# A change to a kernel

A Trainium2 kernel in raw Bass. Each change is traced through the code before it is run; then its result is given, and at the end why.

## The inputs

The reference program's inputs, by name, type and shape:

~~~text
x: float32 [512, 768]
src: int32 [8704]
dst: int32 [8704]
edge_type_3: int32 [8704]
edge_type_4: int32 [8704]
L0_gnn_W1: float32 [768, 6144]
L0_gnn_a_src1: float32 [8, 768]
L0_gnn_a_dst1: float32 [8, 768]
L0_gnn_b1: float32 [6144]
L0_gnn_W2: float32 [6144, 768]
L0_gnn_a_src2: float32 [1, 768]
L0_gnn_a_dst2: float32 [1, 768]
L0_gnn_b2: float32 [768]
L1_gnn_W1: float32 [3, 768, 768]
L1_gnn_q1: float32 [768, 4]
L1_gnn_k1: float32 [768, 4]
L1_gnn_b1: float32 [768]
L1_gnn_W2: float32 [3, 768, 768]
L1_gnn_q2: float32 [768, 1]
L1_gnn_k2: float32 [768, 1]
L1_gnn_b2: float32 [768]
L2_gnn_W1: float32 [4, 768, 768]
L2_gnn_root1: float32 [768, 768]
L2_gnn_b1: float32 [768]
L2_gnn_W2: float32 [4, 768, 768]
L2_gnn_root2: float32 [768, 768]
L2_gnn_b2: float32 [768]
L2_gnn_W3: float32 [4, 768, 768]
L2_gnn_root3: float32 [768, 768]
L2_gnn_b3: float32 [768]
L3_gnn_W1: float32 [768, 768]
L3_gnn_b1: float32 [768]
L3_gnn_W2: float32 [768, 768]
L3_gnn_b2: float32 [768]
~~~

## The kernel

This version passes the check below. Parts that the changes do not touch are left out, as marked.

~~~python
from contextlib import ExitStack
import concourse.bass as bass
import numpy as np
from concourse import mybir
F32 = mybir.dt.float32
F32R = mybir.dt.float32r
BF16 = mybir.dt.bfloat16
F16 = mybir.dt.float16
I16 = mybir.dt.int16
I32 = mybir.dt.int32
ALU = mybir.AluOpType
ACT = mybir.ActivationFunctionType
P = 128
N = 512
D = 768
E = 8704
NB = N // P
KB = D // P
HW = D // 2
HEADS0 = 8
HEADS1 = 4
REL3 = 3
REL4 = 4
CH = E // P
NEG = -1.0e30
EPS_SOFTMAX = 1e-16
EPS_NORM = 1e-5
SLOPE = 0.2
GROUPS = [(0, 24), (24, 46), (46, CH)]
PACK = 2.0 ** -12
SHIFT = -0.375
ROUND = 1.5 * 2.0 ** 23
PAIRS = [(1, 0, 1, 0, 1), (1, 2, 3, 2, 3), (0, 0, 1, 4, 5)]
SLOT3 = 4
TOTAL = 7
BIG = 4096.0
def count_edges(nc, edges, counts, masks, flag):
    with ExitStack() as ctx:
        def sb(name, shape, dt):
            return ctx.enter_context(nc.sbuf_tensor(name, shape, dt))
        def sem(name):
            return ctx.enter_context(nc.semaphore(name))
        edge_i = sb("edge_i", [P, 4, CH], I32)
        edge_f = sb("edge_f", [P, 4, CH], F32)
        first = sb("first", [P, CH], F32)
        weight = sb("weight", [P, len(PAIRS), CH], F32)
        node_i = sb("node_i", [P, N], I32)
        node_f = sb("node_f", [P, N], F16)
        src_hot = sb("src_hot", [P, 2, N], BF16)
        dst_hot = sb("dst_hot", [P, 2, N], BF16)
        packed = sb("packed", [P, NB, N], F32)
        whole = sb("whole", [P, NB, N], F32)
        sum_a = sb("sum_a", [P, NB, N], F32)
        sum_b = sb("sum_b", [P, NB, N], F32)
        total = sb("total", [P, NB, N], F32)
        rel_a = sb("rel_a", [P, NB, N], F32)
        rel_b = sb("rel_b", [P, NB, N], F32)
        rel_c = sb("rel_c", [P, NB, N], F32)
        out16 = sb("out16", [P, 2, NB, N], I16)
        mask = sb("mask", [P, 4, NB, N], BF16)
        most = sb("most", [P, 1], F32)
        most_row = sb("most_row", [1, 1], F32)
        flag_i = sb("flag_i", [1, 1], I32)
        ident = sb("ident_c", [P, P], F32)
        ps = ctx.enter_context(nc.psum_tensor("count_ps", [P, 2, NB, N], F32))
        edges_in = sem("edges_in")
        setup = sem("setup")
        iota_done = sem("iota_done")
        ident_done = sem("ident_done")
        hot_ready = sem("hot_ready")
        hot_used = sem("hot_used")
        tile_read = sem("tile_read")
        unpack = sem("unpack")
        unpacked = sem("unpacked")
        out16_ready = sem("out16_ready")
        stored = sem("stored")
        all_done = sem("all_done")
        turned = sem("turned")
        mask_read = sem("mask_read")
        most_ready = sem("most_ready")
        flag_ready = sem("flag_ready")
        chunk_end = []
        for pair in range(len(PAIRS)):
            for lo, hi in GROUPS:
                chunk_end.append(CH * pair + hi)
        block = ctx.enter_context(nc.Block())
        @block.sync
        def _(sp):
            sp.dma_start(edge_i[:], edges).then_inc(edges_in, 16)
            done = 0
            for pair, (_, _, _, slot_a, slot_b) in enumerate(PAIRS):
                for half, slot in enumerate((slot_a, slot_b)):
                    done += 1
                    sp.wait_ge(out16_ready, done)
                    sp.dma_start(counts[slot], out16[:, half]).then_inc(stored, 16)
            for half, slot in enumerate((SLOT3 + 2, TOTAL)):
                done += 1
                sp.wait_ge(out16_ready, done)
                sp.dma_start(counts[slot], out16[:, half]).then_inc(stored, 16)
            for r in range(4):
                sp.wait_ge(mask_read, NB * (r + 1))
                sp.dma_start(masks[r], mask[:, r]).then_inc(stored, 16)
            sp.wait_ge(flag_ready, 1)
            sp.dma_start(flag, flag_i[:]).then_inc(stored, 16)
            sp.wait_ge(stored, 16 * (done + 5))
        @block.gpsimd
        def _(pool):
            nc.gpsimd.iota(node_i[:], pattern=[[1, N]], base=0, channel_multiplier=0).then_inc(iota_done, 1)
            nc.gpsimd.memset(ident[:], 0.0).then_inc(unpack, 1)
            pool.wait_ge(unpack, 1)
            nc.gpsimd.affine_select(out=ident[:], in_=ident[:], compare_op=ALU.not_equal, fill=1.0, base=0,
                                    pattern=[[-1, P]], channel_multiplier=1).then_inc(ident_done, 1)
            steps = [1]
            def step(ins):
                steps[0] += 1
                ins.then_inc(unpack, 1)
                pool.wait_ge(unpack, steps[0])
            group = 0
            for pair in range(len(PAIRS)):
                for g in range(len(GROUPS)):
                    group += 1
                    pool.wait_ge(tile_read, NB * group)
                    step(nc.gpsimd.tensor_scalar(whole[:], packed[:], ROUND, -ROUND, ALU.add, ALU.add))
                    if g == 0:
                        step(nc.gpsimd.tensor_tensor(sum_a[:], packed[:], whole[:], ALU.subtract))
                        nc.gpsimd.tensor_copy(sum_b[:], whole[:]).then_inc(unpacked, 1)
                        pool.wait_ge(unpacked, group)
                    else:
                        step(nc.gpsimd.tensor_tensor(packed[:], packed[:], whole[:], ALU.subtract))
                        step(nc.gpsimd.tensor_tensor(sum_b[:], sum_b[:], whole[:], ALU.add))
                        nc.gpsimd.tensor_tensor(sum_a[:], sum_a[:], packed[:], ALU.add).then_inc(unpacked, 1)
                        pool.wait_ge(unpacked, group)
                keep_a, keep_b = (rel_a, rel_b) if pair == 2 else (sum_a, sum_b)
                step(nc.gpsimd.tensor_scalar(keep_a[:], sum_a[:], -SHIFT * len(GROUPS), 1.0 / PACK, ALU.add, ALU.mult))
                if pair == 2:
                    step(nc.gpsimd.tensor_copy(rel_b[:], sum_b[:]))
                if pair:
                    pool.wait_ge(stored, 32 * pair)
                nc.gpsimd.tensor_copy(out16[:, 0], keep_a[:]).then_inc(out16_ready, 1)
                nc.gpsimd.tensor_copy(out16[:, 1], keep_b[:]).then_inc(out16_ready, 1)
                if pair == 0:
                    step(nc.gpsimd.tensor_tensor(total[:], sum_a[:], sum_b[:], ALU.add))
                elif pair == 1:
                    step(nc.gpsimd.tensor_tensor(total[:], total[:], sum_a[:], ALU.add))
                    step(nc.gpsimd.tensor_tensor(total[:], total[:], sum_b[:], ALU.add))
            step(nc.gpsimd.tensor_tensor(rel_c[:], total[:], rel_a[:], ALU.subtract))
            step(nc.gpsimd.tensor_tensor(rel_c[:], rel_c[:], rel_b[:], ALU.subtract))
            pool.wait_ge(stored, 32 * len(PAIRS))
            nc.gpsimd.tensor_copy(out16[:, 0], rel_c[:]).then_inc(out16_ready, 1)
            nc.gpsimd.tensor_copy(out16[:, 1], total[:]).then_inc(out16_ready, 1)
        @block.scalar
        def _(act):
            for group, end in enumerate(chunk_end):
                act.wait_ge(hot_used, end)
                if group:
                    act.wait_ge(unpacked, group)
                for m in range(NB):
                    nc.scalar.activation(packed[:, m], ps[:, group % 2, m], ACT.Copy, bias=SHIFT).then_inc(tile_read, 1)
        @block.vector
        def _(dve):
            n = [0]
            def step(ins):
                n[0] += 1
                ins.then_inc(setup, 1)
                dve.wait_ge(setup, n[0])
            dve.wait_ge(iota_done, 1)
            nc.vector.tensor_copy(node_f[:], node_i[:]).then_inc(setup, 1)
            n[0] += 1
            dve.wait_ge(edges_in, 16)
            step(nc.vector.tensor_copy(edge_f[:], edge_i[:]))
            for pair, (kinds, type_a, type_b, _, _) in enumerate(PAIRS):
                kind = edge_f[:, 2 + kinds, :]
                step(nc.vector.tensor_scalar(first[:], kind, float(type_a), PACK, ALU.is_equal, ALU.mult))
                step(nc.vector.scalar_tensor_tensor(weight[:, pair, :], kind, float(type_b), first[:],
                                                    ALU.is_equal, ALU.add))
            def one_hot(chunk, pair, c, half):
                nc.vector.tensor_scalar(src_hot[:, half], node_f[:], edge_f[:, 0, bass.ds(c, 1)], None, ALU.is_equal)
                nc.vector.tensor_scalar(dst_hot[:, half], node_f[:], edge_f[:, 1, bass.ds(c, 1)],
                                        weight[:, pair, bass.ds(c, 1)], ALU.is_equal, ALU.mult).then_inc(hot_ready, 1)
            for pair in range(len(PAIRS)):
                for g, (lo, hi) in enumerate(GROUPS):
                    start = lo
                    if pair == 0 and g == 0:
                        one_hot(0, pair, 0, 0)
                        one_hot(1, pair, 1, 1)
                        start = 2
                    with dve.Fori(0, (hi - start) // 2) as i:
                        c = i * 2 + start
                        for half in range(2):
                            dve.wait_ge(hot_used, c + (CH * pair + half - 1))
                            one_hot(c, pair, c + half, half)
            dve.wait_ge(out16_ready, 8)
            nc.vector.tensor_reduce(most[:], total[:], mybir.AxisListType.XY, ALU.max).then_inc(most_ready, 1)
            for t in range(4 * NB):
                dve.wait_ge(turned, t + 1)
                nc.vector.tensor_scalar(mask[:, t // NB, t % NB], ps[:, 0, t % NB], 0.0, NEG,
                                        ALU.is_equal, ALU.mult).then_inc(mask_read, 1)
            dve.wait_ge(turned, 4 * NB + 1)
            step(nc.vector.tensor_reduce(most_row[:], ps[0:1, 1, 0, 0:P], mybir.AxisListType.X, ALU.max))
            nc.vector.tensor_scalar(flag_i[:], most_row[:], BIG, None, ALU.is_ge).then_inc(flag_ready, 1)
        @block.tensor
        def _(pe):
            group = 0
            for pair in range(len(PAIRS)):
                for lo, hi in GROUPS:
                    bank = group % 2
                    if group >= 2:
                        pe.wait_ge(tile_read, NB * (group - 1))
                    def chunk(number, half, first, last):
                        pe.wait_ge(hot_ready, number + 1)
                        for m in range(NB):
                            mm = nc.tensor.matmul(ps[:, bank, m], src_hot[:, half, m * P:(m + 1) * P],
                                                  dst_hot[:, half], start=first, stop=last, skip_group_check=True)
                        mm.then_inc(hot_used, 1)
                    base = CH * pair
                    chunk(base + lo, 0, True, False)
                    chunk(base + lo + 1, 1, False, False)
                    with pe.Fori(0, (hi - lo - 4) // 2) as i:
                        c = i * 2 + (lo + 2)
                        chunk(c + base, 0, False, False)
                        chunk(c + (base + 1), 1, False, False)
                    chunk(base + hi - 2, 0, False, False)
                    chunk(base + hi - 1, 1, False, True)
                    group += 1
            pe.wait_ge(out16_ready, 8)
            pe.wait_ge(ident_done, 1)
            pe.wait_ge(tile_read, NB * group)
            for t, table in enumerate((total, rel_a, rel_b, rel_c)):
                for m in range(NB):
                    if t:
                        pe.wait_ge(mask_read, NB * (t - 1) + m + 1)
                    for s in range(NB):
                        mm = nc.tensor.transpose(ps[:, 0, m, s * P:(s + 1) * P], table[:, s, m * P:(m + 1) * P], ident[:])
                    mm.then_inc(turned, 1)
            pe.wait_ge(most_ready, 1)
            nc.tensor.transpose(ps[0:1, 1, 0, 0:P], most[:], ident[:]).then_inc(turned, 1)
WEIGHT_BLOCKS = 2 * HEADS0 + 2 * REL3 + 3 * (REL4 + 1) + 2
NORM_AT = (1, 2, 5, 7)
B_ROW_AT = (1, 2, 5, 7)
SD_AT = (1, 2, 3, 5)
HEAD_STEPS = 39
PIECES = [(0, slice(0, P)), (1, slice(0, 64)), (1, slice(64, P)), (2, slice(0, P)),
          (3, slice(0, P)), (4, slice(0, 64)), (4, slice(64, P)), (5, slice(0, P))]
def graph_layers(nc, x, weights, attn0, attn1, attn2, bias_cols, bias_rows, counts, masks, flag, kept, out):
    PASSES = 2 * WEIGHT_BLOCKS
    with ExitStack() as ctx:
        def sb(name, shape, dt):
            return ctx.enter_context(nc.sbuf_tensor(name, shape, dt))
        def sem(name):
            return ctx.enter_context(nc.semaphore(name))
# ... lines 251 to 257 left out
        mask = sb("edge_mask", [P, NB, N], BF16)
# ... lines 259 to 264 left out
        ident = sb("ident", [P, P], F32)
# ... lines 266 to 297 left out
        ps = ctx.enter_context(nc.psum_tensor("ps", [P, 8, N], F32))
# ... lines 299 to 341 left out
        step = sem("step")
# ... lines 343 to 350 left out
        @block.sync
        def _(sp):
            for p in range(3):
                sp.dma_start(w_raw[:, p], weights[0, p]).then_inc(raw_in[p], 16)
            with sp.Fori(1, PASSES) as j:
                for p in range(3):
                    sp.wait_ge(w_low, j * 3 + (p - 2))
                    sp.dma_start(w_raw[:, p], weights[bass.ds(j, 1), p]).then_inc(raw_in[p], 16)
        @block.gpsimd
        def _(pool):
            nc.gpsimd.memset(ident[:], 0.0).then_inc(consts, 1)
            nc.gpsimd.memset(ones_f, 1.0).then_inc(consts, 1)
            pool.wait_ge(consts, 2)
            nc.gpsimd.affine_select(out=ident[:], in_=ident[:], compare_op=ALU.not_equal, fill=1.0, base=0,
                                    pattern=[[-1, P]], channel_multiplier=1).then_inc(consts, 1)
            with pool.Fori(0, PASSES // 2) as i:
                for slot in range(2):
                    for p in range(3):
                        pool.wait_ge(w_high, i * 6 + (3 * slot + p + 1))
                        nc.gpsimd.tensor_tensor(w_pair[:, slot, 1, 2 * p:2 * p + 2, :], w_raw[:, p],
                                                w_pair[:, slot, 0, 2 * p:2 * p + 2, :].bitcast(F32),
                                                ALU.subtract).then_inc(w_low, 1)
        @block.tensor
        def _(pe):
            def product(j, m, left, free, value):
                pe.wait_ge(free, value)
                for k in range(KB):
                    if m == 0 and k % 2 == 0:
                        pe.wait_ge(w_low, j * 3 + (k // 2 + 1))
                    for a, b in ((0, 0), (0, 1), (1, 0)):
                        mm = nc.tensor.matmul(ps[:, m, 0:HW], left[:, a, k, m * P:(m + 1) * P], w_pair[:, slot_of[0], b, k, :],
                                              start=(k == 0 and a + b == 0), stop=(k == KB - 1 and a == 1))
                mm.then_inc(prod_done, 1)
            slot_of = [0]
            def turn_small(table, width):
                for m in range(NB):
                    mm = nc.tensor.transpose(ps[0:width, 6, m * P:(m + 1) * P], table[:, m, :], ident[:])
                mm.then_inc(misc_done, 1)
            def spread_source():
                nc.tensor.matmul(ps[:, 7, :], ones[0:2, :], q_rows[0:2, :], start=True, stop=True).then_inc(misc_done, 1)
            def spread_uv():
                nc.tensor.matmul(ps[:, 7, :], pick[:, 0, :], q_rows[:], start=True, stop=True)
                nc.tensor.matmul(ps[:, 6, :], pick[:, 1, :], q_rows[:], start=True, stop=True).then_inc(misc_done, 1)
            def turn(count):
                for f in range(KB):
                    if f >= 2:
                        pe.wait_ge(turn_lo, count + f - 1)
                    for m in range(NB):
                        mm = nc.tensor.transpose(ps[:, 4 + f % 2, m * P:(m + 1) * P], acc[:, m, f * P:(f + 1) * P], ident[:])
                    mm.then_inc(turn_done, 1)
            pe.wait_ge(consts, 5)
            pe.wait_ge(small_in, 32)
# ... lines 403 to 405 left out
            def head(h, parity, j_rows, j_out, with_next, with_last):
# ... lines 407 to 446 left out
                for s in range(NB):
                    for a in range(2):
                        mm = nc.tensor.matmul(ps[:, 6, :], ones[:], prob[:, a, s, :], start=(s + a == 0), stop=(s + a == NB))
                mm.then_inc(misc_done, 1)
                pe.wait_ge(rows_ready, h * 8 + 8)
                for f in range(KB):
                    if with_last or f >= 2:
                        pe.wait_ge(agg_read, h * 6 + (f - 1))
                    for s in range(NB):
                        for a, b in ((0, 0), (0, 1), (1, 0)):
                            mm = nc.tensor.matmul(ps[:, 4 + f % 2, :], rows[parity][:, a, s, f * P:(f + 1) * P], prob[:, b, s, :],
                                                  start=(s + a + b == 0), stop=(s == NB - 1 and a == 1))
                    mm.then_inc(agg_done, 1)
            def out_product(x_head, j, before):
                pe.wait_ge(x_lo, x_head * 10 + 10)
# ... lines 462 to 490 left out
            def row_sums(source, weights_of, first_sem, first_value, units):
                for m in range(NB):
                    for s in range(NB):
                        for a in range(2):
                            mm = nc.tensor.matmul(ps[:, 5, 2 * m:2 * m + 2], weights_of[:, a, s, m * P:(m + 1) * P], ones[:, 0:2],
                                                  start=(s + a == 0), stop=(s + a == NB))
                mm.then_inc(misc_done, 1)
                for u in range(8):
                    n, m = u // 4, u % 4
# ... lines 500 to 503 left out
                    for s in range(NB):
                        for a, b in ((0, 0), (0, 1), (1, 0)):
                            mm = nc.tensor.matmul(ps[:, m, 0:HW], weights_of[:, a, s, m * P:(m + 1) * P],
                                                  source[:, b, s, n * HW:(n + 1) * HW],
                                                  start=(s + a + b == 0), stop=(s == NB - 1 and a == 1))
                    mm.then_inc(row_done, 1)
            pe.wait_ge(x_lo, 84)
            pe.wait_ge(rows_split, NB)
# ... lines 512 to 514 left out
            def max_round(kc_count, q_count, part):
                if part == 0:
                    pe.wait_ge(kc_ready, kc_count)
                    turn_small(kc, 2)
                else:
                    pe.wait_ge(q_ready, q_count)
                    spread_source()
# ... lines 522 to 541 left out
            for g in range(REL3 * HEADS1):
# ... lines 543 to 551 left out
                for s in range(NB):
# ... lines 553 to 560 left out
                    for c in range(2):
                        f = chunk0 + c
                        for a, b in ((0, 0), (0, 1), (1, 0)):
                            mm = nc.tensor.matmul(ps[:, 2 * (h % 2) + c, :], rows[r][:, a, s, f * P:(f + 1) * P], prob[:, b, s, :],
                                                  start=(begin and a + b == 0), stop=(end and a == 1))
                    mm.then_inc(p_used, 1)
            pe.wait_ge(x_lo, 140)
            for r in range(REL3):
# ... lines 569 to 579 left out
            def uv_round(r, x_count):
                pe.wait_ge(uv_ready, 11)
                pe.wait_ge(vb_ready, 21 + r)
                turn_small(uvc[:, r, 0], 4)
                pe.wait_ge(q_ready, 46 + r)
                pe.wait_ge(x_pre, x_count)
                spread_uv()
# ... lines 587 to 599 left out
            turn(2 * KB)
            def edge_sums(number, cnt):
                pe.wait_ge(cnt_lo, cnt)
                for f in range(KB):
# ... lines 604 to 612 left out
                    for s in range(NB):
                        for a in range(2):
                            if s + a:
                                mm = nc.tensor.matmul(bank, rows[0][:, a, s, f * P:(f + 1) * P], prob[:, 0, s, :],
                                                      start=False, stop=(s + a == NB))
                    mm.then_inc(edge_done, 1)
            def degrees(spread_only):
                for s in range(NB):
                    for a in range(2):
                        mm = nc.tensor.matmul(ps[:, 6, :], ones[:], prob[:, a, s, :], start=(s + a == 0), stop=(s + a == NB))
                if not spread_only:
                    for m in range(NB):
                        for s in range(NB):
                            for a in range(2):
                                mm = nc.tensor.matmul(ps[:, 7, 2 * m:2 * m + 2], prob[:, a, s, m * P:(m + 1) * P], ones[:, 0:2],
                                                      start=(s + a == 0), stop=(s + a == NB))
                mm.then_inc(misc_done, 1)
            def layer_product(j, left, added):
                for u in range(8):
                    n, m = u // 4, u % 4
                    slot_of[0] = n
                    product(j + n, m, left, acc_added, added + 4 * n - 4 + m + 1)
# ... lines 635 to 668 left out
        def _(act):
            def copy(dst, src):
                return nc.scalar.activation(dst, src, ACT.Copy)
            def split_high(j, slot, wait=True):
                for p in range(3):
                    act.wait_ge(raw_in[p], j * 16 + 16)
                    if p == 0 and wait:
                        act.wait_ge(prod_done, j * 4 - 4)
                    copy(w_pair[:, slot, 0, 2 * p:2 * p + 2, :], w_raw[:, p]).then_inc(w_high, 1)
            def copy_tile(j, m, q, first=False):
                act.wait_ge(prod_done, j * 4 + (m + 1))
                if not first:
                    act.wait_ge(rows_ready, q - 1)
                copy(hv[:, m % 2], ps[:, m, 0:HW]).then_inc(tile_copied, 1)
            def copy_rows(count, width):
                act.wait_ge(misc_done, count)
                copy(q_rows[0:width, :], ps[0:width, 6, :]).then_inc(q_ready, 1)
            def copy_v(count):
                act.wait_ge(misc_done, count)
                copy(v_bc[:], ps[:, 6, :]).then_inc(vb_ready, 1)
            def exponential(w, slot, bias):
                act.wait_ge(x_pre, w + 1)
                nc.scalar.activation(xt[:, slot], xt[:, slot], ACT.Exp, bias=bias).then_inc(x_exp, 1)
            def high(w, slot, dst, part=slice(0, P)):
                act.wait_ge(x_mid, w + 1)
                copy(dst, xt[part, slot]).then_inc(x_hi, 1)
            def turn(count):
                for f in range(KB):
                    act.wait_ge(turn_done, count + f + 1)
                    copy(cols_x[:, 0, f, :], ps[:, 4 + f % 2, :]).then_inc(turn_hi, 1)
            act.dma_start(acc[:], x).then_inc(res_in, 16)
            act.dma_start(b_cols[:], bias_cols).then_inc(small_in, 16)
            act.dma_start(flag_sb[:], flag).then_inc(small_in, 16)
            act.dma_start(vec, attn0[0:1].partition_broadcast(P)).then_inc(vec_in, 16)
            act.dma_start(count16[0], counts[TOTAL]).then_inc(cnt_in, 16)
            act.dma_start(mask[:], masks[0]).then_inc(mask_in, 16)
            split_high(0, 0, wait=False)
            split_high(1, 1, wait=False)
# ... lines 707 to 856 left out
            def edge_high(number, dst):
                for f in range(KB):
                    t = number * KB + f
                    act.wait_ge(y_done, t + 1)
                    copy(dst[:, 0, f, :], xt[:, f % 2]).then_inc(y_hi, 1)
# ... lines 862 to 900 left out
            def mark(ins):
                local[0] += 1
                ins.then_inc(step, 1)
            def wait_steps():
                dve.wait_ge(step, base[0] + local[0])
            def wait_all_but_one():
                dve.wait_ge(step, base[0] + (local[0] - 1))
            def sub(dst, a, b):
                return nc.vector.tensor_tensor(dst, a, b, ALU.subtract)
            def add(dst, a, b):
                return nc.vector.tensor_tensor(dst, a, b, ALU.add)
            def copy(dst, src):
                return nc.vector.tensor_copy(dst, src)
            def dot(scratch, a, b, start, total):
                return nc.vector.tensor_tensor_reduce(out=scratch, in0=a, in1=b, scale=1.0, scalar=start,
                                                      op0=ALU.mult, op1=ALU.add, accum_out=total)
            def f32(ap):
                return ap.bitcast(F32)
            def turn(count):
                for f in range(KB):
                    dve.wait_ge(turn_hi, count + f + 1)
                    sub(cols_x[:, 1, f, :], ps[:, 4 + f % 2, :], f32(cols_x[:, 0, f, :])).then_inc(turn_lo, 1)
# ... lines 923 to 936 left out
            def source_columns(term, scaled):
                mark(nc.vector.tensor_copy(kc[:, :, 0].bitcast(F32R), term))
                if scaled is not None:
                    nc.vector.tensor_scalar(scaled[0], term, 1.0 - SLOPE, None, ALU.mult)
                    nc.vector.tensor_scalar(scaled[1], term, SLOPE, None, ALU.mult)
                wait_steps()
                sub(kc[:, :, 1], term, kc[:, :, 0]).then_inc(kc_ready, 1)
# ... lines 944 to 953 left out
            def leaky(z):
                wait_steps()
                mark(nc.vector.scalar_tensor_tensor(z, z, SLOPE, z, ALU.mult, ALU.max))
                wait_steps()
# ... lines 958 to 966 left out
            def exponent(w, slot, source, first=False):
                if not first:
                    dve.wait_ge(x_lo, w - 1)
                nc.vector.scalar_tensor_tensor(xt[:, slot], ps[:, 7, :], source, v_bc[:], ALU.add, ALU.max).then_inc(x_pre, 1)
            def weigh(w, slot, count):
                dve.wait_ge(x_exp, w + 1)
                nc.vector.scalar_tensor_tensor(xt[:, slot], xt[:, slot], 1.0, count, ALU.min, ALU.mult).then_inc(x_mid, 1)
            def low(w, slot, dst, high, part=slice(0, P)):
                dve.wait_ge(x_hi, w + 1)
                sub(dst, xt[part, slot], f32(high)).then_inc(x_lo, 1)
            def elu_start(w, read, slot, bank, bias, part=slice(0, P)):
                dve.wait_ge(x_lo, w - 1)
                nc.vector.tensor_tensor(yt[part, slot], bank[part], r_den[part], ALU.mult).then_inc(agg_read, 1)
                dve.wait_ge(agg_read, read + 1)
                nc.vector.tensor_scalar(xt[part, slot], yt[part, slot], bias, 0.0, ALU.add, ALU.min).then_inc(x_pre, 1)
            def elu_end(w, slot, bias, part=slice(0, P)):
                mark(nc.vector.tensor_scalar(yt[part, slot], yt[part, slot], bias, 0.0, ALU.add, ALU.max))
                wait_steps()
                dve.wait_ge(x_exp, w + 1)
                nc.vector.scalar_tensor_tensor(xt[part, slot], xt[part, slot], -1.0, yt[part, slot],
                                               ALU.add, ALU.add).then_inc(x_mid, 1)
            def denominators(bank):
                mark(nc.vector.tensor_scalar(r_den[:], bank, EPS_SOFTMAX, None, ALU.add))
                wait_steps()
                nc.vector.reciprocal(r_den[:], r_den[:]).then_inc(rd_done, 1)
# ... lines 992 to 1005 left out
            def rows_tile(x_head, parity, u):
                split_tile(x_head * 8 + u, u % 4, u // 4, rows[parity],
                           [(vec[:, v], al[:, parity, v]) for v in range(2)])
# ... lines 1009 to 1023 left out
            def small_uv(h, parity, first=False):
                target = al[:, parity, 1]
                maxima(h * 5 + 2, mx, h + 1, None if first else h * 10)
                mark(add(mx[:], mx[:], target))
                leaky(mx[:])
                u_and_v(target, mx[:], uv[:, 0], uv[:, 1], [uvc[:, 0, 0, :, i] for i in range(4)]).then_inc(uv_ready, 1)
# ... lines 1030 to 1074 left out
            def split_rows(last_added=None):
                for m in range(NB):
                    mark(copy(rows[0][:, 0, m, :], acc[:, m, :]))
                wait_steps()
                for m in range(NB):
                    sub(rows[0][:, 1, m, :], acc[:, m, :], f32(rows[0][:, 0, m, :])).then_inc(rows_split, 1)
# ... lines 1081 to 1166 left out
            def scale_sources(r, heads):
                span = slice(0, heads)
                for i, by in enumerate((1.0 - SLOPE, SLOPE)):
                    nc.vector.tensor_scalar(ks1[:, i, r, span], al1[:, 0, r, span], by, None, ALU.mult)
# ... lines 1171 to 1253 left out
            def count_low(number, src):
                dve.wait_ge(cnt_hi, number)
                sub(prob[:, 1], src, f32(prob[:, 0])).then_inc(cnt_lo, 1)
# ... lines 1257 to 1307 left out
            def split_scaled():
                for m in range(NB):
                    mark(nc.vector.tensor_scalar(acc[:, m, :], acc[:, m, :], zc[:, 1, m:m + 1], None, ALU.mult))
                wait_steps()
                split_rows()
# ... lines 1313 to 1334 left out
def kernel(**inputs):
# ... lines 1336 to 1341 left out
    order = [first0[:, 0], first0[:, 1]]
# ... lines 1343 to 1363 left out
    dram = {name: nc.dram_tensor(name, v.shape, mybir.dt.from_np(v.dtype), kind="ExternalInput").ap()
            for name, v in arrays.items()}
    out = nc.dram_tensor("out", [P, NB, D], F32, kind="ExternalOutput").ap()
    counts = nc.dram_tensor("counts", [8, P, NB, N], I16).ap()
    masks = nc.dram_tensor("masks", [4, P, NB, N], BF16).ap()
    flag = nc.dram_tensor("flag", [1, 1], I32).ap()
    kept = nc.dram_tensor("kept", [P, NB, D], F32).ap()
# ... lines 1371 to 1376 left out
~~~

## The check

Each version is built for the chip and then run in the instruction-level simulator with its race detector on. The run must end, and the outputs must be finite and agree with the reference within bounds. A version can fail by a data race, a semaphore race, a deadlock, NaN or inf, wrong values, a read of memory that it has not written, or a refusal by the build. The simulator fills memory that was never written with NaN and refuses most reads of bytes that still belong to an earlier tile. The race detector takes semaphore waits and drains, with what follows from them, as order. Queue order serves between TensorE's matmuls and transposes, except in the row-tile case below; on another engine it does not order a compute instruction's write after an earlier compute instruction's read, whatever the distance. It also counts as data races, when nothing orders them, two engines on one PSUM bank and 32-partition quadrant, reads included; two matmuls from different row tiles of one tiling mode into one bank and quadrant; and two Pool instructions in which different Q7 cores both read or both write the same 16 partitions, the cores being counted from each operand's start partition. A wait on an engine's compute instruction covers its earlier compute instructions. Most reads of SBUF or PSUM bytes last written under another tensor's name are refused, padding included.

## Change 1, to the kernel above

~~~diff
--- before.py
+++ after.py
@@ -26,7 +26,7 @@
 EPS_SOFTMAX = 1e-16
 EPS_NORM = 1e-5
 SLOPE = 0.2
-GROUPS = [(0, 24), (24, 46), (46, CH)]
+GROUPS = [(0, 24), (24, 48), (48, CH)]
 PACK = 2.0 ** -12
 SHIFT = -0.375
 ROUND = 1.5 * 2.0 ** 23
@@ -40,29 +40,32 @@
             return ctx.enter_context(nc.sbuf_tensor(name, shape, dt))
         def sem(name):
             return ctx.enter_context(nc.semaphore(name))
+        most_chunks = max(hi - lo for lo, hi in GROUPS)
         edge_i = sb("edge_i", [P, 4, CH], I32)
         edge_f = sb("edge_f", [P, 4, CH], F32)
         first = sb("first", [P, CH], F32)
         weight = sb("weight", [P, len(PAIRS), CH], F32)
         node_i = sb("node_i", [P, N], I32)
         node_f = sb("node_f", [P, N], F16)
-        src_hot = sb("src_hot", [P, 2, N], BF16)
-        dst_hot = sb("dst_hot", [P, 2, N], BF16)
-        packed = sb("packed", [P, NB, N], F32)
-        whole = sb("whole", [P, NB, N], F32)
-        sum_a = sb("sum_a", [P, NB, N], F32)
-        sum_b = sb("sum_b", [P, NB, N], F32)
+        src_hot = sb("src_hot", [P, CH, N], BF16)
+        dst_hot = sb("dst_hot", [P, most_chunks, N], BF16)
+        packed = sb("packed", [P, 2, NB, N], F32)
+        whole = sb("whole", [P, 2, NB, N], F32)
+        sum_a = sb("sum_a", [P, 2, NB, N], F32)
+        sum_b = sb("sum_b", [P, 2, NB, N], F32)
         total = sb("total", [P, NB, N], F32)
-        rel_a = sb("rel_a", [P, NB, N], F32)
-        rel_b = sb("rel_b", [P, NB, N], F32)
         rel_c = sb("rel_c", [P, NB, N], F32)
-        out16 = sb("out16", [P, 2, NB, N], I16)
-        mask = sb("mask", [P, 4, NB, N], BF16)
+        out16 = sb("out16", [P, 4, NB, N], I16)
         most = sb("most", [P, 1], F32)
         most_row = sb("most_row", [1, 1], F32)
         flag_i = sb("flag_i", [1, 1], I32)
-        ident = sb("ident_c", [P, P], F32)
+        ident_f = sb("ident_f", [P, P], F32)
+        ident_b = sb("ident_b", [P, P], BF16)
+        has_edge = src_hot[:, 0:4 * NB]
+        mask = src_hot[:, 4 * NB:8 * NB]
         ps = ctx.enter_context(nc.psum_tensor("count_ps", [P, 2, NB, N], F32))
+        def turned_tile(t, m):
+            return ps[:, (t + 1) % 2, m].bitcast(BF16)[:, 0:N]
         edges_in = sem("edges_in")
         setup = sem("setup")
         iota_done = sem("iota_done")
@@ -70,92 +73,125 @@
         hot_ready = sem("hot_ready")
         hot_used = sem("hot_used")
         tile_read = sem("tile_read")
-        unpack = sem("unpack")
+        rounded = sem("rounded")
+        summed = sem("summed")
         unpacked = sem("unpacked")
+        scaled = sem("scaled")
+        total_done = sem("total_done")
         out16_ready = sem("out16_ready")
         stored = sem("stored")
-        all_done = sem("all_done")
+        last_whole = sem("last_whole")
+        last_part = sem("last_part")
+        last_b = sem("last_b")
+        last_a = sem("last_a")
+        c_part = sem("c_part")
+        c_ready = sem("c_ready")
+        has_ready = sem("has_ready")
         turned = sem("turned")
-        mask_read = sem("mask_read")
+        mask_act = sem("mask_act")
+        mask_dve = sem("mask_dve")
         most_ready = sem("most_ready")
         flag_ready = sem("flag_ready")
-        chunk_end = []
-        for pair in range(len(PAIRS)):
-            for lo, hi in GROUPS:
-                chunk_end.append(CH * pair + hi)
+        spans = [(CH * pair + lo, CH * pair + hi) for pair in range(len(PAIRS)) for lo, hi in GROUPS]
+        per_pair = len(GROUPS)
+        last = len(spans) - 1
         block = ctx.enter_context(nc.Block())
         @block.sync
         def _(sp):
             sp.dma_start(edge_i[:], edges).then_inc(edges_in, 16)
-            done = 0
-            for pair, (_, _, _, slot_a, slot_b) in enumerate(PAIRS):
-                for half, slot in enumerate((slot_a, slot_b)):
-                    done += 1
-                    sp.wait_ge(out16_ready, done)
-                    sp.dma_start(counts[slot], out16[:, half]).then_inc(stored, 16)
-            for half, slot in enumerate((SLOT3 + 2, TOTAL)):
-                done += 1
-                sp.wait_ge(out16_ready, done)
+            order = [(PAIRS[0][4], 1), (PAIRS[0][3], 0), (PAIRS[1][4], 1), (PAIRS[1][3], 0), (TOTAL, 3),
+                     (PAIRS[2][4], 1), (PAIRS[2][3], 0), (SLOT3 + 2, 2)]
+            for done, (slot, half) in enumerate(order):
+                sp.wait_ge(out16_ready, done + 1)
                 sp.dma_start(counts[slot], out16[:, half]).then_inc(stored, 16)
-            for r in range(4):
-                sp.wait_ge(mask_read, NB * (r + 1))
-                sp.dma_start(masks[r], mask[:, r]).then_inc(stored, 16)
+            for r, (ready, value) in enumerate(((mask_act, NB), (mask_dve, NB), (mask_act, 2 * NB), (mask_dve, 2 * NB))):
+                sp.wait_ge(ready, value)
+                sp.dma_start(masks[r], mask[:, r * NB:(r + 1) * NB]).then_inc(stored, 16)
             sp.wait_ge(flag_ready, 1)
             sp.dma_start(flag, flag_i[:]).then_inc(stored, 16)
-            sp.wait_ge(stored, 16 * (done + 5))
+            sp.wait_ge(stored, 16 * (len(order) + 5))
         @block.gpsimd
         def _(pool):
             nc.gpsimd.iota(node_i[:], pattern=[[1, N]], base=0, channel_multiplier=0).then_inc(iota_done, 1)
-            nc.gpsimd.memset(ident[:], 0.0).then_inc(unpack, 1)
-            pool.wait_ge(unpack, 1)
-            nc.gpsimd.affine_select(out=ident[:], in_=ident[:], compare_op=ALU.not_equal, fill=1.0, base=0,
+            nc.gpsimd.memset(ident_f[:], 0.0).then_inc(summed, 1)
+            pool.wait_ge(summed, 1)
+            nc.gpsimd.affine_select(out=ident_f[:], in_=ident_f[:], compare_op=ALU.not_equal, fill=1.0, base=0,
                                     pattern=[[-1, P]], channel_multiplier=1).then_inc(ident_done, 1)
-            steps = [1]
-            def step(ins):
-                steps[0] += 1
-                ins.then_inc(unpack, 1)
-                pool.wait_ge(unpack, steps[0])
-            group = 0
-            for pair in range(len(PAIRS)):
-                for g in range(len(GROUPS)):
-                    group += 1
-                    pool.wait_ge(tile_read, NB * group)
-                    step(nc.gpsimd.tensor_scalar(whole[:], packed[:], ROUND, -ROUND, ALU.add, ALU.add))
-                    if g == 0:
-                        step(nc.gpsimd.tensor_tensor(sum_a[:], packed[:], whole[:], ALU.subtract))
-                        nc.gpsimd.tensor_copy(sum_b[:], whole[:]).then_inc(unpacked, 1)
-                        pool.wait_ge(unpacked, group)
+            steps = 1
+            for group in range(last):
+                pair, g = divmod(group, per_pair)
+                slot = group % 2
+                pool.wait_ge(rounded, group + 1)
+                if g == 0:
+                    if pair == 2:
+                        pool.wait_ge(total_done, 1)
+                    nc.gpsimd.tensor_tensor(sum_a[:, pair % 2], packed[:, slot], sum_b[:, pair % 2],
+                                            ALU.subtract).then_inc(unpacked, 1)
+                else:
+                    nc.gpsimd.tensor_tensor(packed[:, slot], packed[:, slot], whole[:, slot], ALU.subtract).then_inc(summed, 1)
+                    pool.wait_ge(unpacked, group)
+                    nc.gpsimd.tensor_tensor(sum_b[:, pair % 2], sum_b[:, pair % 2], whole[:, slot], ALU.add).then_inc(summed, 1)
+                    steps += 2
+                    pool.wait_ge(summed, steps)
+                    nc.gpsimd.tensor_tensor(sum_a[:, pair % 2], sum_a[:, pair % 2], packed[:, slot],
+                                            ALU.add).then_inc(unpacked, 1)
+                if g == per_pair - 1:
+                    pool.wait_ge(scaled, pair + 1)
+                    if pair == 0:
+                        nc.gpsimd.tensor_tensor(total[:], sum_a[:, 0], sum_b[:, 0], ALU.add).then_inc(total_done, 1)
                     else:
-                        step(nc.gpsimd.tensor_tensor(packed[:], packed[:], whole[:], ALU.subtract))
-                        step(nc.gpsimd.tensor_tensor(sum_b[:], sum_b[:], whole[:], ALU.add))
-                        nc.gpsimd.tensor_tensor(sum_a[:], sum_a[:], packed[:], ALU.add).then_inc(unpacked, 1)
-                        pool.wait_ge(unpacked, group)
-                keep_a, keep_b = (rel_a, rel_b) if pair == 2 else (sum_a, sum_b)
-                step(nc.gpsimd.tensor_scalar(keep_a[:], sum_a[:], -SHIFT * len(GROUPS), 1.0 / PACK, ALU.add, ALU.mult))
-                if pair == 2:
-                    step(nc.gpsimd.tensor_copy(rel_b[:], sum_b[:]))
-                if pair:
-                    pool.wait_ge(stored, 32 * pair)
-                nc.gpsimd.tensor_copy(out16[:, 0], keep_a[:]).then_inc(out16_ready, 1)
-                nc.gpsimd.tensor_copy(out16[:, 1], keep_b[:]).then_inc(out16_ready, 1)
-                if pair == 0:
-                    step(nc.gpsimd.tensor_tensor(total[:], sum_a[:], sum_b[:], ALU.add))
-                elif pair == 1:
-                    step(nc.gpsimd.tensor_tensor(total[:], total[:], sum_a[:], ALU.add))
-                    step(nc.gpsimd.tensor_tensor(total[:], total[:], sum_b[:], ALU.add))
-            step(nc.gpsimd.tensor_tensor(rel_c[:], total[:], rel_a[:], ALU.subtract))
-            step(nc.gpsimd.tensor_tensor(rel_c[:], rel_c[:], rel_b[:], ALU.subtract))
-            pool.wait_ge(stored, 32 * len(PAIRS))
-            nc.gpsimd.tensor_copy(out16[:, 0], rel_c[:]).then_inc(out16_ready, 1)
-            nc.gpsimd.tensor_copy(out16[:, 1], total[:]).then_inc(out16_ready, 1)
+                        pool.wait_ge(total_done, 1)
+                        nc.gpsimd.tensor_tensor(total[:], total[:], sum_a[:, 1], ALU.add).then_inc(summed, 1)
+                        steps += 1
+                        pool.wait_ge(summed, steps)
+                        nc.gpsimd.tensor_tensor(total[:], total[:], sum_b[:, 1], ALU.add).then_inc(total_done, 1)
+            pool.wait_ge(total_done, 2)
+            for m in range(NB):
+                pool.wait_ge(last_b, m + 1)
+                nc.gpsimd.tensor_tensor(rel_c[:, m], total[:, m], sum_b[:, 0, m], ALU.subtract).then_inc(c_part, 1)
+            for m in range(NB):
+                pool.wait_ge(c_part, m + 1)
+                pool.wait_ge(scaled, 2 + m + 1)
+                nc.gpsimd.tensor_tensor(rel_c[:, m], rel_c[:, m], sum_a[:, 0, m], ALU.subtract).then_inc(c_ready, 1)
         @block.scalar
         def _(act):
-            for group, end in enumerate(chunk_end):
+            def copy(dst, src, bias=0.0, scale=1.0):
+                return nc.scalar.activation(dst, src, ACT.Copy, bias=bias, scale=scale)
+            to_count = dict(scale=1.0 / PACK, bias=-SHIFT * per_pair / PACK)
+            for group, (_, end) in enumerate(spans):
                 act.wait_ge(hot_used, end)
-                if group:
+                if group >= 2:
+                    act.wait_ge(unpacked, group - 1)
+                for m in range(NB):
+                    copy(packed[:, group % 2, m], ps[:, group % 2, m], bias=SHIFT).then_inc(tile_read, 1)
+                pair = group // per_pair - 1
+                if pair >= 0 and group % per_pair == 0:
                     act.wait_ge(unpacked, group)
-                for m in range(NB):
-                    nc.scalar.activation(packed[:, m], ps[:, group % 2, m], ACT.Copy, bias=SHIFT).then_inc(tile_read, 1)
+                    copy(sum_a[:, pair], sum_a[:, pair], **to_count).then_inc(scaled, 1)
+                    if pair:
+                        act.wait_ge(stored, 32)
+                    copy(out16[:, 1], sum_b[:, pair]).then_inc(out16_ready, 1)
+                    act.wait_ge(scaled, pair + 1)
+                    copy(out16[:, 0], sum_a[:, pair]).then_inc(out16_ready, 1)
+                if group == last - 1:
+                    act.wait_ge(total_done, 2)
+                    copy(out16[:, 3], total[:]).then_inc(out16_ready, 1)
+            for m in range(NB):
+                act.wait_ge(turned, m + 1)
+                copy(mask[:, m], turned_tile(0, m), scale=-NEG, bias=NEG).then_inc(mask_act, 1)
+            act.wait_ge(stored, 64)
+            for m in range(NB):
+                act.wait_ge(last_a, m + 1)
+                copy(sum_a[:, 0, m], sum_a[:, 0, m], **to_count).then_inc(scaled, 1)
+            act.wait_ge(last_b, NB)
+            copy(out16[:, 1], sum_b[:, 0]).then_inc(out16_ready, 1)
+            act.wait_ge(scaled, 2 + NB)
+            copy(out16[:, 0], sum_a[:, 0]).then_inc(out16_ready, 1)
+            for m in range(NB):
+                act.wait_ge(turned, NB + m + 1)
+                copy(mask[:, 2 * NB + m], turned_tile(1, m), scale=-NEG, bias=NEG).then_inc(mask_act, 1)
+            act.wait_ge(c_ready, NB)
+            copy(out16[:, 2], rel_c[:]).then_inc(out16_ready, 1)
         @block.vector
         def _(dve):
             n = [0]
@@ -163,9 +199,10 @@
                 n[0] += 1
                 ins.then_inc(setup, 1)
                 dve.wait_ge(setup, n[0])
+            dve.wait_ge(ident_done, 1)
+            nc.vector.tensor_copy(ident_b[:], ident_f[:]).then_inc(ident_done, 1)
             dve.wait_ge(iota_done, 1)
-            nc.vector.tensor_copy(node_f[:], node_i[:]).then_inc(setup, 1)
-            n[0] += 1
+            step(nc.vector.tensor_copy(node_f[:], node_i[:]))
             dve.wait_ge(edges_in, 16)
             step(nc.vector.tensor_copy(edge_f[:], edge_i[:]))
             for pair, (kinds, type_a, type_b, _, _) in enumerate(PAIRS):
@@ -173,67 +210,99 @@
                 step(nc.vector.tensor_scalar(first[:], kind, float(type_a), PACK, ALU.is_equal, ALU.mult))
                 step(nc.vector.scalar_tensor_tensor(weight[:, pair, :], kind, float(type_b), first[:],
                                                     ALU.is_equal, ALU.add))
-            def one_hot(chunk, pair, c, half):
-                nc.vector.tensor_scalar(src_hot[:, half], node_f[:], edge_f[:, 0, bass.ds(c, 1)], None, ALU.is_equal)
-                nc.vector.tensor_scalar(dst_hot[:, half], node_f[:], edge_f[:, 1, bass.ds(c, 1)],
+            def one_hot(pair, c, slot):
+                if pair == 0:
+                    nc.vector.tensor_scalar(src_hot[:, bass.ds(c, 1)], node_f[:], edge_f[:, 0, bass.ds(c, 1)], None, ALU.is_equal)
+                nc.vector.tensor_scalar(dst_hot[:, bass.ds(slot, 1)], node_f[:], edge_f[:, 1, bass.ds(c, 1)],
                                         weight[:, pair, bass.ds(c, 1)], ALU.is_equal, ALU.mult).then_inc(hot_ready, 1)
-            for pair in range(len(PAIRS)):
-                for g, (lo, hi) in enumerate(GROUPS):
-                    start = lo
-                    if pair == 0 and g == 0:
-                        one_hot(0, pair, 0, 0)
-                        one_hot(1, pair, 1, 1)
-                        start = 2
-                    with dve.Fori(0, (hi - start) // 2) as i:
-                        c = i * 2 + start
-                        for half in range(2):
-                            dve.wait_ge(hot_used, c + (CH * pair + half - 1))
-                            one_hot(c, pair, c + half, half)
-            dve.wait_ge(out16_ready, 8)
+            def round_group(group):
+                pair, g = divmod(group, per_pair)
+                dve.wait_ge(tile_read, NB * (group + 1))
+                if g == 0 and pair == 2:
+                    dve.wait_ge(total_done, 1)
+                    dve.wait_ge(out16_ready, 2)
+                nc.vector.tensor_scalar(sum_b[:, pair % 2] if g == 0 else whole[:, group % 2], packed[:, group % 2],
+                                        ROUND, -ROUND, ALU.add, ALU.add).then_inc(rounded, 1)
+            for group, (begin, end) in enumerate(spans):
+                pair = group // per_pair
+                lo = begin - CH * pair
+                with dve.Fori(0, (end - begin) // 2) as i:
+                    for half in range(2):
+                        if group:
+                            dve.wait_ge(hot_used, i * 2 + (spans[group - 1][0] + half + 1))
+                        one_hot(pair, i * 2 + (lo + half), i * 2 + half)
+                if group:
+                    round_group(group - 1)
+            dve.wait_ge(hot_used, spans[last][0])
+            dve.wait_ge(total_done, 2)
+            for m in range(NB):
+                nc.vector.tensor_scalar(has_edge[:, m], total[:, m], 1.0, None, ALU.min).then_inc(has_ready, 1)
             nc.vector.tensor_reduce(most[:], total[:], mybir.AxisListType.XY, ALU.max).then_inc(most_ready, 1)
-            for t in range(4 * NB):
-                dve.wait_ge(turned, t + 1)
-                nc.vector.tensor_scalar(mask[:, t // NB, t % NB], ps[:, 0, t % NB], 0.0, NEG,
-                                        ALU.is_equal, ALU.mult).then_inc(mask_read, 1)
+            slot = last % 2
+            for m in range(NB):
+                dve.wait_ge(tile_read, NB * last + m + 1)
+                nc.vector.tensor_scalar(whole[:, slot, m], packed[:, slot, m], ROUND, -ROUND, ALU.add, ALU.add).then_inc(last_whole, 1)
+            dve.wait_ge(unpacked, last)
+            for m in range(NB):
+                dve.wait_ge(last_whole, m + 1)
+                nc.vector.tensor_tensor(packed[:, slot, m], packed[:, slot, m], whole[:, slot, m], ALU.subtract).then_inc(last_part, 1)
+            for m in range(NB):
+                dve.wait_ge(last_part, m + 1)
+                nc.vector.tensor_tensor(sum_a[:, 0, m], sum_a[:, 0, m], packed[:, slot, m], ALU.add).then_inc(last_a, 1)
+            for m in range(NB):
+                nc.vector.tensor_tensor(sum_b[:, 0, m], sum_b[:, 0, m], whole[:, slot, m], ALU.add).then_inc(last_b, 1)
+            for m in range(NB):
+                dve.wait_ge(last_b, m + 1)
+                nc.vector.tensor_scalar(has_edge[:, NB + m], sum_b[:, 0, m], 1.0, None, ALU.min).then_inc(has_ready, 1)
+            for m in range(NB):
+                dve.wait_ge(scaled, 2 + m + 1)
+                nc.vector.tensor_scalar(has_edge[:, 2 * NB + m], sum_a[:, 0, m], 1.0, None, ALU.min).then_inc(has_ready, 1)
+            for m in range(NB):
+                dve.wait_ge(c_ready, m + 1)
+                nc.vector.tensor_scalar(has_edge[:, 3 * NB + m], rel_c[:, m], 1.0, None, ALU.min).then_inc(has_ready, 1)
+            for t, row in ((2, 1), (3, 3)):
+                for m in range(NB):
+                    dve.wait_ge(turned, NB * t + m + 1)
+                    nc.vector.tensor_scalar(mask[:, NB * row + m], turned_tile(t, m), 1.0, -NEG,
+                                            ALU.subtract, ALU.mult).then_inc(mask_dve, 1)
             dve.wait_ge(turned, 4 * NB + 1)
             step(nc.vector.tensor_reduce(most_row[:], ps[0:1, 1, 0, 0:P], mybir.AxisListType.X, ALU.max))
             nc.vector.tensor_scalar(flag_i[:], most_row[:], BIG, None, ALU.is_ge).then_inc(flag_ready, 1)
         @block.tensor
         def _(pe):
-            group = 0
-            for pair in range(len(PAIRS)):
-                for lo, hi in GROUPS:
-                    bank = group % 2
-                    if group >= 2:
-                        pe.wait_ge(tile_read, NB * (group - 1))
-                    def chunk(number, half, first, last):
-                        pe.wait_ge(hot_ready, number + 1)
-                        for m in range(NB):
-                            mm = nc.tensor.matmul(ps[:, bank, m], src_hot[:, half, m * P:(m + 1) * P],
-                                                  dst_hot[:, half], start=first, stop=last, skip_group_check=True)
-                        mm.then_inc(hot_used, 1)
-                    base = CH * pair
-                    chunk(base + lo, 0, True, False)
-                    chunk(base + lo + 1, 1, False, False)
-                    with pe.Fori(0, (hi - lo - 4) // 2) as i:
-                        c = i * 2 + (lo + 2)
-                        chunk(c + base, 0, False, False)
-                        chunk(c + (base + 1), 1, False, False)
-                    chunk(base + hi - 2, 0, False, False)
-                    chunk(base + hi - 1, 1, False, True)
-                    group += 1
-            pe.wait_ge(out16_ready, 8)
-            pe.wait_ge(ident_done, 1)
-            pe.wait_ge(tile_read, NB * group)
-            for t, table in enumerate((total, rel_a, rel_b, rel_c)):
-                for m in range(NB):
-                    if t:
-                        pe.wait_ge(mask_read, NB * (t - 1) + m + 1)
+            for group, (begin, end) in enumerate(spans):
+                bank = group % 2
+                lo = begin % CH
+                if group >= 2:
+                    pe.wait_ge(tile_read, NB * (group - 1))
+                def chunk(index, start, stop):
+                    pe.wait_ge(hot_ready, index + (begin + 1))
+                    for m in range(NB):
+                        mm = nc.tensor.matmul(ps[:, bank, m], src_hot[:, bass.ds(index + lo, 1), m * P:(m + 1) * P],
+                                              dst_hot[:, bass.ds(index, 1)], start=start, stop=stop, skip_group_check=True)
+                    mm.then_inc(hot_used, 1)
+                chunk(0, True, False)
+                with pe.Fori(0, (end - begin - 2) // 2) as i:
+                    chunk(i * 2 + 1, False, False)
+                    chunk(i * 2 + 2, False, False)
+                chunk(end - begin - 1, False, True)
+            pe.wait_ge(ident_done, 2)
+            for t in range(4):
+                for m in range(NB):
+                    if t == 0:
+                        pe.wait_ge(tile_read, NB * last)
+                    elif t == 1:
+                        pe.wait_ge(tile_read, NB * (last + 1))
+                    else:
+                        pe.wait_ge(mask_act, NB * (t - 2) + m + 1)
+                    pe.wait_ge(has_ready, NB * (t + 1))
                     for s in range(NB):
-                        mm = nc.tensor.transpose(ps[:, 0, m, s * P:(s + 1) * P], table[:, s, m * P:(m + 1) * P], ident[:])
+                        mm = nc.tensor.transpose(turned_tile(t, m)[:, s * P:(s + 1) * P],
+                                                 has_edge[:, NB * t + s, m * P:(m + 1) * P], ident_b[:])
                     mm.then_inc(turned, 1)
             pe.wait_ge(most_ready, 1)
-            nc.tensor.transpose(ps[0:1, 1, 0, 0:P], most[:], ident[:]).then_inc(turned, 1)
+            pe.wait_ge(mask_dve, 1)
+            nc.tensor.transpose(ps[0:1, 1, 0, 0:P], most[:], ident_f[:]).then_inc(turned, 1)
 WEIGHT_BLOCKS = 2 * HEADS0 + 2 * REL3 + 3 * (REL4 + 1) + 2
 NORM_AT = (1, 2, 5, 7)
 B_ROW_AT = (1, 2, 5, 7)
~~~

### Trace

1. Hunks in order.
- `GROUPS` becomes 24, 24 and 20 chunks.
- Buffers: `src_hot` holds all 68 chunks and `dst_hot` 24. `packed`, `whole`, `sum_a` and `sum_b` get two slots, `out16` gets four, and `rel_a` and `rel_b` go. `ident_b`, `has_edge` and `mask` (views of `src_hot`) and a bf16 `turned_tile` view of PSUM are new.
- Semaphores: `unpack`, `all_done` and `mask_read` go; `rounded`, `summed`, `scaled`, `total_done`, `last_*`, `c_*`, `has_ready`, `mask_act` and `mask_dve` arrive.
- SP: new `order` of eight count stores, then masks from two semaphores.
- Pool: groups 0 to 7, totals, `rel_c`.
- ACT: PSUM reads, scaling, `out16` copies, half the masks, and waits on `stored`.
- DVE: hot rows, rounding, the last group, other masks.
- PE: indexed chunks and bf16 transposes.

2. Space. `src_hot` is 69632 B per partition, `dst_hot` 24576, the four double slots 65536, `total` and `rel_c` 16384, `out16` 16384, the rest about 7100. That is about 199600 B, under the usable space of about 208 KiB. PSUM stays at 16 KiB. Space closes.

3. Hot slots. From group 1 on, each DVE trip waits `hot_used` for `i * 2 + (spans[group - 1][0] + half + 1)`. Group 1, slot 0 waits for 1; its last, slot 23, waits for 24, the last use in group 0. Group 3 follows a group of 20: slot 23 waits for 48+24 = 72, which is chunk 71, inside group 3 itself. Does that block? PE needs `hot_ready` 72 for it, reached after group 3's slot 3, already issued, and `tile_read` 8, which ACT gives after groups 0 and 1. It proceeds. Group 6 likewise needs `tile_read` 20; ACT group 4 needs `unpacked` 3, coming from `round_group(2)`, which precedes group 6. No cycle.

4. PE loop. With 24 chunks: index 0, eleven trips covering 1 to 22, then 23. With 20: nine trips covering 1 to 18, then 19. Bank reuse at group g waits for `tile_read` 4(g-1), hence for ACT's reads of group g-2. The order holds.

5. Double slots. ACT group g writes `packed[:, g % 2]` after `unpacked` g-1, so Pool has finished group g-2. DVE's write of `whole` follows `tile_read` of the same group and inherits that order. For pair 2, `round_group(6)` writes `sum_b[:, 0]` after `total_done` 1 and `out16_ready` 2, hence after Pool's and ACT's old reads; Pool's group 6 write of `sum_a[:, 0]` follows `rounded` 7. Pool's in-place chains wait on `summed` and `unpacked`. These close.

6. Values. ACT computes `scale * in + bias`: 4096·x + 1.125·4096, matching the old add-then-multiply. A group holds at most 24·128 = 3072 edges, 0.75 after `PACK`; shifted by 0.375 it stays within ±0.375, so rounding is right. Masks: 1 gives 0 and 0 gives -1e30 in both forms.

7. Tail aliasing. `has_edge` takes `src_hot` 0 to 15 and `mask` 16 to 31. DVE waits for `hot_used` 184, the start of group 8, which reads only rows 48 to 67. Same tensor name throughout. Closed.

8. Tail PSUM. t=0 goes to half 1 after `tile_read` 32 (group 7 read), t=1 to half 0 after 36, t=2 and t=3 after `mask_act` 1..4 and 5..8. The last transpose waits for `mask_dve` 1, DVE's read of that bank. The bf16 transposes write contiguous even runs, which the Trainium skill's PSUM page says land at their own addresses. t=1 carries `sum_b` to row 2 and t=2 carries `sum_a` to row 1, as intended.

9. `ident_done` has two incrementing engines. DVE increments only after `dve.wait_ge(ident_done, 1)`, so the first wait can be met by Pool's increment alone, and PE's wait for 2 needs both. No ambiguity.

10. `stored`. SP issues each count store after only `sp.wait_ge(out16_ready, done + 1)`, never waiting for an earlier store. First wait on ACT: `act.wait_ge(stored, 32)` in group 6. Only stores 1 and 2 can be out then, because `out16_ready` stands at 2; 32 needs both in full. Sound.

11. Second wait: `act.wait_ge(stored, 64)` after the first masks. It is meant to show that stores 3 and 4, from `out16[:, 1]` and `out16[:, 0]`, have finished reading. By then ACT has executed `copy(out16[:, 3], total[:]).then_inc(out16_ready, 1)` in group 7, so `out16_ready` is 5 and SP may already have issued store 5 (TOTAL). Can 64 be met without store 3? Stores 1 and 2 supply 32, and stores 4 and 5 supply 32 more. Yes; partial counts of all three also add up.

12. Does the queue order it? All stores leave from SP. The Trainium skill's DMA page says completion is not FIFO per issuing engine, and warns that two DMAs in flight on one semaphore let a later one's early increments fill an earlier one's count. Nothing else holds ACT: the `turned`, `last_a`, `last_b` and `scaled` waits come from compute engines. After the wait ACT rewrites `out16[:, 1]` and `out16[:, 0]`, which stores 3 and 4 read. In the old code each `stored` wait equalled everything issued so far (32, 64, 96); store 5 here breaks that. In time, store 3 is issued many microseconds earlier, so the values would likely be right, but the order is not proven.

13. Remaining waits. The final `stored` wait is 16·13, all thirteen stores, so it is unambiguous. The tail chain `last_a` → `scaled` → `c_ready` → `has_ready` → `turned` → masks has no cycle, and ACT's wait for 64 depends on stores SP can issue.

14. Weighing. Buffers, banks, loop counts and values close. One fault stands: the wait for 64 can be met by different sets of increments, with the possible overwrite of `out16` as its consequence. The ambiguous wait is met before the overwrite, so a semaphore race on `stored` is the forecast. The doubt left is whether the detector takes SP's stores as completing in order.

Verdict before the run: it fails with a semaphore race (chance of passing: 24 in 100).

### Result

The version failed with a semaphore race.

~~~text
SemaphoreRace: Activation (I-229) waits for semaphore $113 stored >= 64, which can be met by SP (I-58) (incremented it to 48), SP (I-60) (incremented it to 64) and also by SP (I-60) (incremented it to 64), SP (I-62) (incremented it to 80): on hardware the wait may pass after either.
~~~

## Trying a fix

Steps 11 and 12 found this fault. I-58, I-60 and I-62 are stores 3, 4 and 5, raising `stored` to 48, 64 and 80; the wait of I-229 for 64 must come before ACT's fifth `out16_ready` increment, which lets SP issue store 5.

~~~diff
--- before.py
+++ after.py
@@ -175,4 +175,5 @@
                     copy(out16[:, 0], sum_a[:, pair]).then_inc(out16_ready, 1)
                 if group == last - 1:
+                    act.wait_ge(stored, 64)
                     act.wait_ge(total_done, 2)
                     copy(out16[:, 3], total[:]).then_inc(out16_ready, 1)
@@ -180,5 +181,4 @@
                 act.wait_ge(turned, m + 1)
                 copy(mask[:, m], turned_tile(0, m), scale=-NEG, bias=NEG).then_inc(mask_act, 1)
-            act.wait_ge(stored, 64)
             for m in range(NB):
                 act.wait_ge(last_a, m + 1)
~~~

In group 7 `out16_ready` stands at 4, so only stores 1 to 4 can add up to 64, and store 5 follows the wait through `out16_ready` 5. ACT's later rewrites of `out16[:, 0]` and `out16[:, 1]` remain behind it in program order. Stores 3 and 4 depend on group 6 copies alone, so no cycle appears. Space and counts stay the same. The remaining risk is a tail fault that the first message hid. Chance of passing: 88 in 100.

The patched version passed the check.

The pass confirms that store 5 was the increment to hold back; the patched version was not run on a chip. It cures the fault. The try's "must come before" is too strong: with an SP wait for `stored` 64 ahead of the TOTAL store, store 5's increments would follow the ones that ACT's wait counts, and ACT's wait could stay where change 1 put it. The patch gives up the overlap of the `out16[:, 3]` copy, store 5 and ACT's group 8 reads with stores 3 and 4.

## Why change 1 failed

A count on a shared completion semaphore proves particular DMAs done only where every increment that it leaves out is ordered after the wait or after the increments that it counts. In change 1 store 5's increments are ordered after neither. The Trainium skill's page on DMA says that a later DMA's increments can fill an earlier one's count. The passing kernel waited for 32, 64 and 96, each everything issued by then. A chip could store overwritten counts (not run).

The trace in hindsight. The forecast before the first run was right, and steps 11 and 12 decided it. Recounted, these hold: about 199600 B of space, group 3's slot 23 waiting for 48+24 = 72, `hot_used` 184, PE trips of eleven and nine, and 16·13 at the end. The remark in step 12 that values "would likely be right" is a timing guess that no run tests. The result settles step 14's doubt: the detector does not take SP's stores as completing in order. The patched version passed, so no second fault showed, and the points closed in steps 3 to 9 stand in the simulator.

To carry over. When a change lets another DMA be issued before a wait on a shared completion semaphore, check that the wait counts that DMA's increments too, or that they are ordered after the increments that the wait counts; otherwise the later DMA can fill the count while an earlier one is still under way.
